# A change to a kernel

A Trainium2 kernel in Tile for eight cores. Each change is traced through the code before it is run; then its result is given, and at the end why.

## The inputs

From the reference program:

~~~python
kernel_name = 'mk_hybrid_d1_jaxref_r4_d22c1f'
~~~

The reference program's inputs, by name, type and shape, before any split over the cores:

~~~text
L0_attn_a_x: bfloat16 [4, 2048, 256]
L0_attn_a_W_q: bfloat16 [256, 256]
L0_attn_a_W_k: bfloat16 [256, 256]
L0_attn_a_W_v: bfloat16 [256, 256]
L0_attn_a_W_o: bfloat16 [256, 256]
L0_attn_a_b_o: bfloat16 [256]
L0_attn_b_time_decay: bfloat16 [256]
L0_attn_b_time_mix_k: bfloat16 [256]
L0_attn_b_time_mix_v: bfloat16 [256]
L0_attn_b_time_mix_r: bfloat16 [256]
L0_attn_b_Wk: bfloat16 [256, 256]
L0_attn_b_Wv: bfloat16 [256, 256]
L0_attn_b_Wr: bfloat16 [256, 256]
L0_attn_b_Wo: bfloat16 [256, 256]
L0_ffn_W_exp: bfloat16 [256, 1024]
L0_ffn_b_exp: bfloat16 [1024]
L0_ffn_up_weights: bfloat16 [10, 512, 2, 2]
L0_ffn_up_bias: bfloat16 [1024]
L0_ffn_down_weights: bfloat16 [10, 512, 2, 2]
L0_ffn_W_con: bfloat16 [1024, 256]
L0_ffn_b_con: bfloat16 [256]
L0_ffn_down_bias: bfloat16 [256]
~~~

## The kernel

This version passes the check below.

~~~python
import numpy as np
import concourse.bass as bass
from concourse import mybir
BF = mybir.dt.bfloat16
F32 = mybir.dt.float32
ALU = mybir.AluOpType
ACTF = mybir.ActivationFunctionType
P = 128
GROUPS = [list(range(8))]
NCH = 4
EPS = 1e-5
def input_shard_spec():
    full = ("core_a", "core_b", "hbm")
    return {
        "L0_attn_a_x": (("core_a", "core_b"), None, None),
        "L0_attn_a_W_q": (None, "hbm"),
        "L0_attn_a_W_k": (None, "hbm"),
        "L0_attn_a_W_v": (None, "hbm"),
        "L0_ffn_W_exp": (None, full),
        "L0_ffn_b_exp": (full,),
    }
class K:
    pass
def bc(ap, axis, n):
    a = ap.unsqueeze(axis)
    shape = list(a.shape)
    shape[axis] = n
    return a.to_broadcast(shape)
def kernel(tc, ins, outs):
    nc = tc.nc
    out = outs[0]
    x_d = ins["L0_attn_a_x"]
    import contextlib
    st = contextlib.ExitStack()
    with st:
        const = st.enter_context(tc.sbuf_pool(name="const", bufs=1))
        work = st.enter_context(tc.sbuf_pool(name="work", bufs=2))
        ppool = st.enter_context(tc.sbuf_pool(name="ppool", bufs=12))
        ps_s = st.enter_context(tc.psum_pool(name="ps_s", bufs=2))
        ps_o = st.enter_context(tc.psum_pool(name="ps_o", bufs=2))
        ps_p = st.enter_context(tc.psum_pool(name="ps_p", bufs=2))
        pid = nc.partition_id()
        h = nc.vector.snap(pid % 2)
        bp = nc.vector.snap(pid // 2)
        def pp(shape, dt, name):
            return ps_p.tile(shape, dt, tag="pp", name=name)
        x_sb = const.tile([P, 16, 256], BF, name="x_sb")
        xv = x_d[0].rearrange("(n p) f -> p n f", p=P)
        for c in range(NCH):
            nc.sync.dma_start(out=x_sb[:, 4 * c:4 * c + 4, :], in_=xv[:, 4 * c:4 * c + 4, :])
        wqkv = const.tile([P, 3, 2, 128], BF, name="wqkv")
        for i, n in enumerate(("q", "k", "v")):
            nc.scalar.dma_start(out=wqkv[:, i], in_=ins["L0_attn_a_W_" + n][:, :].rearrange("(f p) c -> p f c", p=P))
        wo = const.tile([P, 2, 256], BF, name="wo")
        nc.scalar.dma_start(out=wo[:], in_=ins["L0_attn_a_W_o"][:, :].rearrange("(f p) c -> p f c", p=P))
        rows = const.tile([1, 3, 256], BF, name="rows")
        nc.gpsimd.dma_start(out=rows[:, 0, :], in_=ins["L0_attn_a_b_o"][:].unsqueeze(0))
        nc.gpsimd.dma_start(out=rows[:, 1, :], in_=ins["L0_ffn_b_con"][:].unsqueeze(0))
        nc.gpsimd.dma_start(out=rows[:, 2, :], in_=ins["L0_ffn_down_bias"][:].unsqueeze(0))
        ones1 = const.tile([1, P], BF, name="ones1")
        nc.vector.memset(ones1[:], 1.0)
        identf = const.tile([P, P], F32, name="identf")
        nc.gpsimd.memset(identf[:], 1.0)
        nc.gpsimd.affine_select(out=identf[:], in_=identf[:], pattern=[[-1, P]], compare_op=ALU.is_equal, fill=0.0, base=0, channel_multiplier=1)
        ident = const.tile([P, P], BF, name="ident")
        nc.vector.tensor_copy(out=ident[:], in_=identf[:])
        pm = const.tile([P, 2], F32, name="pm")
        pmi = const.tile([P, 8, 16], F32, name="pmi")
        nc.vector.tensor_copy(out=pmi[:], in_=identf[:].rearrange("p (a c) -> p a c", c=16))
        for e in range(2):
            nc.vector.tensor_reduce(out=pm[:, e:e + 1], in_=pmi[:].rearrange("p (i e) c -> p e i c", e=2)[:, e], axis=mybir.AxisListType.XY, op=ALU.add)
        nhalf = const.tile([P, 8], F32, name="nhalf")
        nc.vector.memset(nhalf[:], -0.5)
        def ln_stats(src_blocks, tagname):
            n = len(src_blocks)
            st_ = work.tile([P, n, 6], F32, tag=tagname + "st", name=tagname + "st")
            mv = work.tile([P, n, 2], F32, tag=tagname + "mv", name=tagname + "mv")
            for i, s in enumerate(src_blocks):
                nc.vector.bn_stats(out=st_[:, i, :], in_=s)
                nc.vector.bn_aggr(out=mv[:, i, :], in_=st_[:, i, :])
            ve = work.tile([P, n], F32, tag=tagname + "ve", name=tagname + "ve")
            rs = work.tile([P, n], F32, tag=tagname + "rs", name=tagname + "rs")
            nc.gpsimd.tensor_scalar(out=ve[:], in0=mv[:, :, 1], scalar1=EPS, scalar2=None, op0=ALU.add)
            nc.gpsimd.tensor_tensor(out=rs[:], in0=ve[:], in1=nhalf[:, 0:n], op=ALU.pow)
            return mv, rs
        def ln_T(src_blocks, dst, tagname):
            n = len(src_blocks)
            mv, rs = ln_stats(src_blocks, tagname)
            xh = work.tile([P, n, 256], BF, tag=tagname + "xh", name=tagname + "xh")
            for i, s in enumerate(src_blocks):
                nc.vector.tensor_scalar(out=xh[:, i, :], in0=s, scalar1=mv[:, i, 0:1], scalar2=rs[:, i:i + 1], op0=ALU.subtract, op1=ALU.mult)
            t = pp([P, 2, n * P], BF, tagname + "tp")
            for f in range(2):
                for i in range(n):
                    nc.tensor.transpose(t[:, f, i * P:(i + 1) * P], xh[:, i, f * P:(f + 1) * P], ident[:])
            nc.vector.tensor_copy(out=dst, in_=t[:])
        KT = const.tile([P, 2048], BF, name="KT")
        VA = const.tile([P, 16, 8, 17], BF, name="VA")
        nc.gpsimd.memset(VA[:], 1.0)
        LR = const.tile([P, 16, 8], F32, name="LR")
        QT = {}
        def qkv(c):
            xT = work.tile([P, 2, 512], BF, tag="xT1", name="xT1")
            ln_T([x_sb[:, 4 * c + i, :] for i in range(4)], xT[:], "l1")
            kp = pp([P, 512], F32, "kp")
            for f in range(2):
                nc.tensor.matmul(kp[:], lhsT=wqkv[:, 1, f, :], rhs=xT[:, f, :], start=f == 0, stop=f == 1)
            nc.vector.tensor_copy(out=KT[:, 512 * c:512 * c + 512], in_=kp[:])
            qp = pp([P, 512], F32, "qp")
            for f in range(2):
                nc.tensor.matmul(qp[:], lhsT=wqkv[:, 0, f, :], rhs=xT[:, f, :], start=f == 0, stop=f == 1)
            for e in range(2):
                q = work.tile([P, 512], BF, tag="q%d" % e, name="q%d" % e)
                nc.vector.tensor_scalar(out=q[:], in0=qp[:], scalar1=pm[:, e:e + 1], scalar2=None, op0=ALU.mult)
                QT[c, e] = q
            vp = pp([P, 4, P], F32, "vp")
            for i in range(4):
                for f in range(2):
                    nc.tensor.matmul(vp[:, i, :], lhsT=xT[:, f, i * P:(i + 1) * P], rhs=wqkv[:, 2, f, :], start=f == 0, stop=f == 1)
            for i in range(4):
                nc.vector.tensor_copy(out=VA[:, 4 * c + i, :, 0:16], in_=vp[:, i, :].rearrange("p (g d) -> p g d", d=16))
        def attention(c):
            ctx = work.tile([P, 4, P], BF, tag="ctx", name="ctx")
            cv = ctx[:].rearrange("p q (i e d) -> p q e i d", e=2, d=16)
            for e in range(2):
                o = ps_o.tile([P, 4, 4, 17], F32, tag="o", name="o")
                first = True
                nkb = 4 * c + 4
                for kb in range(nkb):
                    j = max(0, kb - 4 * c)
                    n = 512 - 128 * j
                    for ip in range(2):
                        s = ps_s.tile([P, 2, 512], F32, tag="s", name="s")
                        for u in range(2):
                            i = 2 * ip + u
                            nc.tensor.matmul(s[:, u, 0:n], lhsT=KT[32 * i:32 * i + 32, kb * P:(kb + 1) * P],
                                             rhs=QT[c, e][32 * i:32 * i + 32, 128 * j:512], start=True, stop=True)
                        p = ppool.tile([P, 2, 512], BF, tag="p", name="p")
                        nc.scalar.activation(out=p[:, :, 0:n], in_=s[:, :, 0:n], func=ACTF.Exp, scale=0.25)
                        if kb >= 4 * c:
                            nc.gpsimd.affine_select(out=p[:, :, 0:P], in_=p[:, :, 0:P], pattern=[[0, 2], [1, P]],
                                                    compare_op=ALU.is_ge, fill=0.0, base=0, channel_multiplier=-1)
                        for u in range(2):
                            i = 2 * ip + u
                            for qb in range(j, 4):
                                nc.tensor.matmul(o[:, qb, i, :], lhsT=p[:, u, (qb - j) * P:(qb - j + 1) * P], rhs=VA[:, kb, 2 * i + e, :],
                                                 start=first, stop=(kb == 4 * c + qb), skip_group_check=True)
                                first = False
                lr = LR[:, 4 * c:4 * c + 4, :].rearrange("p q (i e) -> p q e i", e=2)[:, :, e]
                nc.vector.reciprocal(out=lr, in_=o[:, :, :, 16])
                for qb in range(4):
                    nc.vector.tensor_tensor(out=cv[:, qb, e], in0=o[:, qb, :, 0:16], in1=bc(lr[:, qb], 2, 16), op=ALU.mult)
            return ctx
        def allgather(dst, src):
            with tc.collective(replica_groups=GROUPS, shared_outs=[dst], sems=1) as cc:
                (recv,) = cc.sems
                inc = cc.remote_dma_broadcast_einops(dst, src, remote_sem=recv, repeat="R p f -> S p R f")
                cc.wait_inc(recv, inc, acquire=[dst])
        W = K()
        def setup_weights():
            wexp = const.tile([P, 2, P], BF, name="wexp")
            nc.sync.dma_start(out=wexp[:], in_=ins["L0_ffn_W_exp"][:, :].rearrange("(f p) c -> p f c", p=P))
            bexp = const.tile([P, 1], BF, name="bexp")
            nc.gpsimd.dma_start(out=bexp[:], in_=ins["L0_ffn_b_exp"][:].unsqueeze(1))
            wcon = const.tile([P, 8, 256], BF, name="wcon")
            nc.sync.dma_start(out=wcon[:], in_=ins["L0_ffn_W_con"][:, :].rearrange("(n p) c -> p n c", p=P))
            upb = const.tile([P, 8], BF, name="upb")
            nc.gpsimd.dma_start(out=upb[:], in_=ins["L0_ffn_up_bias"][:].rearrange("(n p) -> p n", p=P))
            wb = {}
            w3 = {}
            for nm in ("up", "down"):
                wd = ins["L0_ffn_%s_weights" % nm]
                t = const.tile([P, 7, 256], BF, name="wb_" + nm)
                src = wd[0:7, bass.ds(pid * 64, 64), :, :].rearrange("s n o i -> s (n o i)")
                nc.gpsimd.dma_start(out=t[:], in_=src.partition_broadcast(P))
                wb[nm] = t
                t3 = const.tile([P, 3, 4, 4], BF, name="w3_" + nm)
                nc.sync.dma_start(out=t3[:], in_=wd[7:10].rearrange("s (n p) o i -> p s n (o i)", p=P))
                w3[nm] = t3
            def tbuild(nm, eng, down):
                cur = identf
                for i in (reversed(range(7)) if down else range(7)):
                    s = 2 ** i
                    n = 64 // s
                    w = wb[nm][:, i, :].rearrange("p (n s o i) -> p n s o i", n=n, s=s, o=2)
                    nxt = work.tile([P, P], F32, tag="tb" + nm, name="tb" + nm)
                    m0 = work.tile([P, P], F32, tag="tm0" + nm, name="tm0" + nm)
                    m1 = work.tile([P, P], F32, tag="tm1" + nm, name="tm1" + nm)
                    y = cur[:].rearrange("p (n t s) -> p n t s", n=n, t=2)
                    for t in range(2):
                        ov = [m0, m1]
                        for k in range(2):
                            wk = w[:, :, :, k, t] if down else w[:, :, :, t, k]
                            eng.tensor_tensor(out=ov[k][:].rearrange("p (n t s) -> p n t s", n=n, t=2)[:, :, t, :], in0=wk, in1=y[:, :, k, :], op=ALU.mult)
                    eng.tensor_tensor(out=nxt[:], in0=m0[:], in1=m1[:], op=ALU.add)
                    cur = nxt
                r = const.tile([P, P], BF, name="T" + nm)
                eng.tensor_copy(out=r[:], in_=cur[:])
                return r
            Tu = tbuild("up", nc.vector, False)
            Td = tbuild("down", nc.gpsimd, True)
            def mbuild(nm):
                w3v = w3[nm]
                X = const.tile([P, 2, 2, 2, 2, 2], F32, name="X" + nm)
                M = const.tile([P, 2, 2, 2, 2, 4], F32, name="M" + nm)
                w7 = w3v[:, 0].rearrange("p (a2 a1) (o i) -> p a2 a1 o i", a2=2, o=2)
                w8 = w3v[:, 1].rearrange("p (a2 b0) (o i) -> p a2 b0 o i", a2=2, o=2)
                w9 = w3v[:, 2].rearrange("p (b1 b0) (o i) -> p b1 b0 o i", b1=2, o=2)
                for a2 in range(2):
                    for b0 in range(2):
                        for b1 in range(2):
                            nc.gpsimd.tensor_tensor(out=X[:, a2, b0, b1], in0=w7[:, a2, :, b0, :], in1=bc(w8[:, a2, b0, b1, :], 2, 2), op=ALU.mult)
                for b2_ in range(2):
                    for b1 in range(2):
                        for b0 in range(2):
                            nc.gpsimd.tensor_tensor(out=M[:, b2_, b1, b0], in0=X[:, :, b0, b1].rearrange("p a2 a1 a0 -> p a2 (a1 a0)"),
                                                    in1=bc(w9[:, b1, b0, b2_, :], 2, 4), op=ALU.mult)
                return M[:].rearrange("p a b c d e -> p (a b c) (d e)")
            Mu = mbuild("up")
            Md = mbuild("down")
            gmine = const.tile([P, 516], BF, name="gmine")
            nc.vector.memset(gmine[:, 512:516], 0.0)
            wt = pp([P, 256], BF, "wt")
            for f in range(2):
                nc.tensor.transpose(wt[:, f * P:(f + 1) * P], wexp[:, f, :], ident[:])
            wexpT = const.tile([P, 256], BF, name="wexpT")
            nc.vector.tensor_copy(out=wexpT[:], in_=wt[:])
            w1 = pp([P, 257], F32, "w1")
            nc.tensor.matmul(w1[:, 0:256], lhsT=Tu[:], rhs=wexpT[:], start=True, stop=True)
            nc.tensor.matmul(w1[:, 256:257], lhsT=Tu[:], rhs=bexp[:], start=True, stop=True)
            nc.vector.tensor_copy(out=gmine[:, 0:256], in_=w1[:, 0:256])
            nc.vector.tensor_copy(out=gmine[:, 512:513], in_=w1[:, 256:257])
            mdk = const.tile([P, 8], F32, name="mdk")
            nc.gpsimd.tensor_copy(out=mdk[:].unsqueeze(2), in_=Md[:, :, bass.ds(pid, 1)])
            z = const.tile([P, 256], F32, name="z0")
            nc.vector.tensor_scalar(out=z[:], in0=wcon[:, 0, :], scalar1=mdk[:, 0:1], scalar2=None, op0=ALU.mult)
            for b in range(1, 8):
                z2 = const.tile([P, 256], F32 if b < 7 else BF, name="z%d" % b)
                nc.vector.scalar_tensor_tensor(out=z2[:], in0=wcon[:, b, :], scalar=mdk[:, b:b + 1], in1=z[:], op0=ALU.mult, op1=ALU.add)
                z = z2
            wc = pp([P, 256], F32, "wc")
            nc.tensor.matmul(wc[:], lhsT=Td[:], rhs=z[:], start=True, stop=True)
            nc.vector.tensor_copy(out=gmine[:, 256:512], in_=wc[:])
            G = const.tile([P, 8, 516], BF, name="G")
            allgather(G[:], gmine[:])
            W.G = G
            bt = const.tile([P, 8, 8], F32, name="bt")
            nc.vector.tensor_tensor(out=bt[:], in0=Mu, in1=bc(G[:, :, 512], 1, 8), op=ALU.mult)
            bs = const.tile([P, 8], F32, name="bs")
            nc.vector.tensor_reduce(out=bs[:], in_=bt[:], axis=mybir.AxisListType.X, op=ALU.add)
            W.bup = const.tile([P, 8], F32, name="bup")
            nc.vector.tensor_tensor(out=W.bup[:], in0=bs[:], in1=upb[:], op=ALU.add)
            W.up = const.tile([P, 2, 1024], BF, name="Wup")
            for g in range(2):
                D = const.tile([P, 8, 4, P], BF, tag="D", name="D")
                for bi in range(8):
                    for bo in range(4):
                        nc.gpsimd.tensor_scalar(out=D[:, bi, bo, :], in0=ident[:], scalar1=Mu[:, 4 * g + bo, bi:bi + 1], scalar2=None, op0=ALU.mult)
                for f in range(2):
                    wp_ = pp([P, 512], F32, "wpp")
                    for bi in range(8):
                        nc.tensor.matmul(wp_[:], lhsT=G[:, bi, f * P:(f + 1) * P], rhs=D[:, bi], start=bi == 0, stop=bi == 7)
                    nc.vector.tensor_copy(out=W.up[:, f, 512 * g:512 * g + 512], in_=wp_[:])
            W.brow = const.tile([1, 2, 256], BF, name="brow")
            nc.vector.tensor_copy(out=W.brow[:], in_=rows[:, 1:3, :])
        def setup_rwkv():
            raw = const.tile([P, 3, 2, 256], BF, name="raw")
            for i, n in enumerate(("Wr", "Wv", "Wo")):
                nc.sync.dma_start(out=raw[:, i], in_=ins["L0_attn_b_" + n][:, :].rearrange("(f p) c -> p f c", p=P))
            cols = const.tile([P, 3, 2], BF, name="cols")
            for i, n in enumerate(("time_decay", "time_mix_v", "time_mix_r")):
                nc.gpsimd.dma_start(out=cols[:, i], in_=ins["L0_attn_b_" + n][:].rearrange("(f p) -> p f", p=P))
            rT = const.tile([P, 2, 256], BF, name="rT")
            oT = const.tile([P, 2, 256], BF, name="oT")
            for dst, i in ((rT, 0), (oT, 2)):
                t = pp([P, 2, 256], BF, "rwT")
                for f in range(2):
                    for g in range(2):
                        nc.tensor.transpose(t[:, f, g * P:(g + 1) * P], raw[:, i, g, f * P:(f + 1) * P], ident[:])
                nc.vector.tensor_copy(out=dst[:], in_=t[:])
            vo = const.tile([P, 2, 256], F32, name="vo")
            t = pp([P, 2, 256], F32, "vo_ps")
            for f in range(2):
                for m in range(2):
                    nc.tensor.matmul(t[:, f, :], lhsT=raw[:, 1, m, f * P:(f + 1) * P], rhs=oT[:, m, :], start=m == 0, stop=m == 1)
            nc.vector.tensor_copy(out=vo[:], in_=t[:])
            mixf = const.tile([P, 2, 2, 2], F32, name="mixf")
            nc.vector.tensor_copy(out=mixf[:, 0], in_=cols[:, 1:3])
            nc.vector.tensor_scalar(out=mixf[:, 1], in0=cols[:, 1:3], scalar1=-1.0, scalar2=1.0, op0=ALU.mult, op1=ALU.add)
            W.xp = const.tile([P, 2, 2, 512], BF, name="Wxp")
            for a in range(2):
                for f in range(2):
                    nc.vector.tensor_scalar(out=W.xp[:, a, f, 0:256], in0=rT[:, f, :], scalar1=mixf[:, a, 1, f:f + 1], scalar2=None, op0=ALU.mult)
                    nc.vector.tensor_scalar(out=W.xp[:, a, f, 256:512], in0=vo[:, f, :], scalar1=mixf[:, a, 0, f:f + 1], scalar2=0.5, op0=ALU.mult, op1=ALU.mult)
            td = const.tile([P, 2], F32, name="td")
            nc.scalar.activation(out=td[:], in_=cols[:, 0], func=ACTF.Exp)
            dec = const.tile([P, 2], F32, name="dec")
            nc.scalar.activation(out=dec[:], in_=td[:], func=ACTF.Exp, scale=-1.0)
            W.d = const.tile([P, 2, 256], F32, name="dB")
            W.dp = const.tile([P, 2, 257], F32, name="dP")
            zero = const.tile([P, 256], F32, name="zeros")
            nc.vector.memset(zero[:], 0.0)
            nc.vector.memset(W.dp[:, :, 0:1], 1.0)
            for f in range(2):
                nc.vector.tensor_scalar(out=W.d[:, f, :], in0=zero[:], scalar1=dec[:, f:f + 1], scalar2=None, op0=ALU.add)
                nc.vector.tensor_tensor_scan(out=W.dp[:, f, 1:257], data0=W.d[:, f, :], data1=zero[:], initial=1.0, op0=ALU.mult, op1=ALU.add)
            W.S = const.tile([P, 2, 2], F32, name="Sst")
            nc.vector.memset(W.S[:], 0.0)
        def ffn(xin, tag, out_dt):
            xT = work.tile([P, 2, 256], BF, tag="fT", name="fT")
            ln_T([xin[:, t, :] for t in range(2)], xT[:], "l2")
            hpre = work.tile([P, 8, 256], F32, tag="hpre", name="hpre")
            for g in range(4):
                hp = pp([P, 2, 256], F32, "hp")
                for u in range(2):
                    hb = 2 * g + u
                    for f in range(2):
                        nc.tensor.matmul(hp[:, u, :], lhsT=W.up[:, f, hb * P:(hb + 1) * P], rhs=xT[:, f, :], start=f == 0, stop=f == 1)
                nc.vector.tensor_tensor(out=hpre[:, 2 * g:2 * g + 2, :], in0=hp[:], in1=bc(W.bup[:, 2 * g:2 * g + 2], 2, 256), op=ALU.add)
            gT = work.tile([P, 8, 256], BF, tag="gT", name="gT")
            nc.scalar.activation(out=gT[:], in_=hpre[:], func=ACTF.Gelu)
            yp = pp([P, 2, 256], F32, "yp")
            for t in range(2):
                for hb in range(8):
                    nc.tensor.matmul(yp[:, t, :], lhsT=gT[:, hb, t * P:(t + 1) * P], rhs=W.G[:, hb, 256:512], start=hb == 0, stop=False)
                for r in range(2):
                    nc.tensor.matmul(yp[:, t, :], lhsT=ones1[:], rhs=W.brow[:, r, :], start=False, stop=r == 1)
            xo = work.tile([P, 2, 256], out_dt, tag=tag, name=tag)
            nc.vector.tensor_tensor(out=xo[:], in0=yp[:], in1=xin[:], op=ALU.add)
            return xo
        def post(c, ctx):
            call = work.tile([P, 8, 512], BF, tag="big", name="call")
            allgather(call[:], ctx[:].rearrange("p q c -> p (q c)"))
            co = work.tile([P, 1, 2, 1, 256], BF, tag="co", name="co")
            cvw = call[:].rearrange("p (r s) (hh c) -> p r s hh c", s=2, hh=2)
            nc.vector.tensor_copy(out=co[:], in_=cvw[:, bass.ds(bp, 1), :, bass.ds(h, 1), :])
            cT = pp([P, 2, 256], BF, "cT")
            for s in range(2):
                for t in range(2):
                    nc.tensor.transpose(cT[:, s, t * P:(t + 1) * P], co[:, 0, s, 0, t * P:(t + 1) * P], ident[:])
            cTs = work.tile([P, 2, 256], BF, tag="cTs", name="cTs")
            nc.vector.tensor_copy(out=cTs[:], in_=cT[:])
            ap = pp([P, 2, 256], F32, "ap")
            for t in range(2):
                for s in range(2):
                    nc.tensor.matmul(ap[:, t, :], lhsT=cTs[:, s, t * P:(t + 1) * P], rhs=wo[:, s, :], start=s == 0, stop=False)
                nc.tensor.matmul(ap[:, t, :], lhsT=ones1[:], rhs=rows[:, 0, :], start=False, stop=True)
            x1 = work.tile([P, 2, 256], F32, tag="x1", name="x1")
            nc.vector.tensor_tensor(out=x1[:].unsqueeze(1), in0=ap[:].unsqueeze(1), in1=x_sb[:, 4 * c:4 * c + 4, :].rearrange("p (hh t) f -> p hh t f", hh=2)[:, bass.ds(h, 1)], op=ALU.add)
            x2 = ffn(x1, "x2", F32)
            xT = work.tile([P, 2, 256], BF, tag="rT3", name="rT3")
            ln_T([x2[:, t, :] for t in range(2)], xT[:], "l2")
            sc = work.tile([P, 2, 257], F32, tag="sc", name="sc")
            nc.vector.memset(sc[:, :, 0:1], 0.0)
            for f in range(2):
                nc.vector.tensor_tensor_scan(out=sc[:, f, 1:257], data0=W.d[:, f, :], data1=xT[:, f, :], initial=0.0, op0=ALU.mult, op1=ALU.add)
            E = work.tile([P, 2], F32, tag="E", name="E")
            nc.vector.tensor_copy(out=E[:], in_=sc[:, :, 256])
            Ea = work.tile([P, 8, 2], F32, tag="Ea", name="Ea")
            allgather(Ea[:], E[:])
            E2t = work.tile([P, 1, 2, 2], F32, tag="E2", name="E2")
            nc.vector.tensor_copy(out=E2t[:], in_=Ea[:].rearrange("p (r s) f -> p r s f", s=2)[:, bass.ds(bp, 1)])
            E2 = E2t[:, 0]
            tmp = work.tile([P, 2], F32, tag="ctmp", name="ctmp")
            nc.vector.tensor_tensor(out=tmp[:], in0=W.dp[:, :, 256], in1=W.S[:, 0, :], op=ALU.mult)
            nc.vector.tensor_tensor(out=W.S[:, 1, :], in0=tmp[:], in1=E2[:, 0], op=ALU.add)
            car = work.tile([P, 1, 2], F32, tag="car", name="car")
            nc.vector.tensor_copy(out=car[:], in_=W.S[:, bass.ds(h, 1), :])
            tmp2 = work.tile([P, 2], F32, tag="ctmp2", name="ctmp2")
            nc.vector.tensor_tensor(out=tmp2[:], in0=W.dp[:, :, 256], in1=W.S[:, 1, :], op=ALU.mult)
            nc.vector.tensor_tensor(out=W.S[:, 0, :], in0=tmp2[:], in1=E2[:, 1], op=ALU.add)
            pv = work.tile([P, 2, 256], BF, tag="pv", name="pv")
            for f in range(2):
                nc.vector.scalar_tensor_tensor(out=pv[:, f, :], in0=W.dp[:, f, 0:256], scalar=car[:, 0, f:f + 1], in1=sc[:, f, 0:256], op0=ALU.mult, op1=ALU.add)
            x3 = work.tile([P, 2, 256], F32, tag="x3", name="x3")
            for t in range(2):
                rp = pp([P, 512], F32, "rp")
                for f in range(2):
                    nc.tensor.matmul(rp[:], lhsT=xT[:, f, t * P:(t + 1) * P], rhs=W.xp[:, 0, f, :], start=f == 0, stop=False)
                for f in range(2):
                    nc.tensor.matmul(rp[:], lhsT=pv[:, f, t * P:(t + 1) * P], rhs=W.xp[:, 1, f, :], start=False, stop=f == 1)
                th = work.tile([P, 256], F32, tag="th", name="th")
                nc.scalar.activation(out=th[:], in_=rp[:, 0:256], func=ACTF.Tanh, scale=0.5)
                u = work.tile([P, 256], F32, tag="u", name="u")
                nc.vector.scalar_tensor_tensor(out=u[:], in0=th[:], scalar=1.0, in1=rp[:, 256:512], op0=ALU.add, op1=ALU.mult)
                nc.vector.tensor_tensor(out=x3[:, t, :], in0=u[:], in1=x2[:, t, :], op=ALU.add)
            x4 = ffn(x3, "x4", BF)
            ev = work.tile([P, 8, 512], BF, tag="big", name="ev")
            allgather(ev[:], x4[:].rearrange("p t c -> p (t c)"))
            for bb in range(4):
                ov = out[bb, 512 * c:512 * c + 512, :].rearrange("(r t p) f -> p r t f", r=2, t=2)
                for r in range(2):
                    eng = nc.sync
                    eng.dma_start(out=ov[:, r], in_=ev[:, 2 * bb + r, :].rearrange("p (t f) -> p t f", t=2))
        qkv(0)
        ctxs = {0: attention(0)}
        setup_weights()
        setup_rwkv()
        for c in range(1, NCH):
            qkv(c)
            ctxs[c] = attention(c)
            post(c - 1, ctxs[c - 1])
        post(NCH - 1, ctxs[NCH - 1])
~~~

## The check

Each version is built for the chip and then run in the instruction-level simulator with its race detector on. The run must end, and the outputs must be finite and agree with the reference within bounds. A version can fail by a data race, a semaphore race, a deadlock, NaN or inf, wrong values, a read of memory that it has not written, or a refusal by the build. The simulator fills memory that was never written with NaN and refuses most reads of bytes that still belong to an earlier tile. Tile gives a tile its slot at its first write; tiles of one tag take their slots in the order in which the code first writes them, while other ready work may be reordered; a deadlock over slots is found when the kernel is built. The race detector takes semaphore waits and drains, with what follows from them, as order. Queue order serves between TensorE's matmuls and transposes, except in the row-tile case below; on another engine it does not order a compute instruction's write after an earlier compute instruction's read, whatever the distance. It also counts as data races, when nothing orders them, two engines on one PSUM bank and 32-partition quadrant, reads included; two matmuls from different row tiles of one tiling mode into one bank and quadrant; and two Pool instructions in which different Q7 cores both read or both write the same 16 partitions, the cores being counted from each operand's start partition. A wait on an engine's compute instruction covers its earlier compute instructions. Most reads of SBUF or PSUM bytes last written under another tensor's name are refused, padding included.

## Change 1, to the kernel above

~~~diff
--- before.py
+++ after.py
@@ -37,10 +37,11 @@
         work = st.enter_context(tc.sbuf_pool(name="work", bufs=2))
         ppool = st.enter_context(tc.sbuf_pool(name="ppool", bufs=12))
         ps_s = st.enter_context(tc.psum_pool(name="ps_s", bufs=2))
-        ps_o = st.enter_context(tc.psum_pool(name="ps_o", bufs=2))
+        ps_o = st.enter_context(tc.psum_pool(name="ps_o", bufs=1))
         ps_p = st.enter_context(tc.psum_pool(name="ps_p", bufs=2))
         pid = nc.partition_id()
         h = nc.vector.snap(pid % 2)
+        pidv = pid
         bp = nc.vector.snap(pid // 2)
         def pp(shape, dt, name):
             return ps_p.tile(shape, dt, tag="pp", name=name)
@@ -54,9 +55,9 @@
         wo = const.tile([P, 2, 256], BF, name="wo")
         nc.scalar.dma_start(out=wo[:], in_=ins["L0_attn_a_W_o"][:, :].rearrange("(f p) c -> p f c", p=P))
         rows = const.tile([1, 3, 256], BF, name="rows")
-        nc.gpsimd.dma_start(out=rows[:, 0, :], in_=ins["L0_attn_a_b_o"][:].unsqueeze(0))
-        nc.gpsimd.dma_start(out=rows[:, 1, :], in_=ins["L0_ffn_b_con"][:].unsqueeze(0))
-        nc.gpsimd.dma_start(out=rows[:, 2, :], in_=ins["L0_ffn_down_bias"][:].unsqueeze(0))
+        nc.sync.dma_start(out=rows[:, 0, :], in_=ins["L0_attn_a_b_o"][:].unsqueeze(0))
+        nc.sync.dma_start(out=rows[:, 1, :], in_=ins["L0_ffn_b_con"][:].unsqueeze(0))
+        nc.sync.dma_start(out=rows[:, 2, :], in_=ins["L0_ffn_down_bias"][:].unsqueeze(0))
         ones1 = const.tile([1, P], BF, name="ones1")
         nc.vector.memset(ones1[:], 1.0)
         identf = const.tile([P, P], F32, name="identf")
@@ -64,11 +65,9 @@
         nc.gpsimd.affine_select(out=identf[:], in_=identf[:], pattern=[[-1, P]], compare_op=ALU.is_equal, fill=0.0, base=0, channel_multiplier=1)
         ident = const.tile([P, P], BF, name="ident")
         nc.vector.tensor_copy(out=ident[:], in_=identf[:])
-        pm = const.tile([P, 2], F32, name="pm")
-        pmi = const.tile([P, 8, 16], F32, name="pmi")
-        nc.vector.tensor_copy(out=pmi[:], in_=identf[:].rearrange("p (a c) -> p a c", c=16))
-        for e in range(2):
-            nc.vector.tensor_reduce(out=pm[:, e:e + 1], in_=pmi[:].rearrange("p (i e) c -> p e i c", e=2)[:, e], axis=mybir.AxisListType.XY, op=ALU.add)
+        pm = const.tile([P, 4], F32, name="pm")
+        for e in range(4):
+            nc.vector.tensor_reduce(out=pm[:, e:e + 1], in_=identf[:].rearrange("p (g e c) -> p e g c", e=4, c=16)[:, e], axis=mybir.AxisListType.XY, op=ALU.add)
         nhalf = const.tile([P, 8], F32, name="nhalf")
         nc.vector.memset(nhalf[:], -0.5)
         def ln_stats(src_blocks, tagname):
@@ -109,9 +108,11 @@
             qp = pp([P, 512], F32, "qp")
             for f in range(2):
                 nc.tensor.matmul(qp[:], lhsT=wqkv[:, 0, f, :], rhs=xT[:, f, :], start=f == 0, stop=f == 1)
-            for e in range(2):
+            qs = work.tile([P, 512], BF, tag="qs", name="qs")
+            nc.vector.tensor_copy(out=qs[:], in_=qp[:])
+            for e in range(4):
                 q = work.tile([P, 512], BF, tag="q%d" % e, name="q%d" % e)
-                nc.vector.tensor_scalar(out=q[:], in0=qp[:], scalar1=pm[:, e:e + 1], scalar2=None, op0=ALU.mult)
+                nc.vector.tensor_scalar(out=q[:], in0=qs[:], scalar1=pm[:, e:e + 1], scalar2=None, op0=ALU.mult)
                 QT[c, e] = q
             vp = pp([P, 4, P], F32, "vp")
             for i in range(4):
@@ -121,35 +122,36 @@
                 nc.vector.tensor_copy(out=VA[:, 4 * c + i, :, 0:16], in_=vp[:, i, :].rearrange("p (g d) -> p g d", d=16))
         def attention(c):
             ctx = work.tile([P, 4, P], BF, tag="ctx", name="ctx")
-            cv = ctx[:].rearrange("p q (i e d) -> p q e i d", e=2, d=16)
-            for e in range(2):
-                o = ps_o.tile([P, 4, 4, 17], F32, tag="o", name="o")
-                first = True
-                nkb = 4 * c + 4
+            cv = ctx[:].rearrange("p q (g e d) -> p q e g d", e=4, d=16)
+            nkb = 4 * c + 4
+            for e in range(4):
+                o = ps_o.tile([P, 2, 512], F32, tag="o", name="o")
+                ov = o[:, :, 0:136].rearrange("p l (q g d) -> p l q g d", q=4, g=2)
                 for kb in range(nkb):
                     j = max(0, kb - 4 * c)
                     n = 512 - 128 * j
-                    for ip in range(2):
-                        s = ps_s.tile([P, 2, 512], F32, tag="s", name="s")
-                        for u in range(2):
-                            i = 2 * ip + u
-                            nc.tensor.matmul(s[:, u, 0:n], lhsT=KT[32 * i:32 * i + 32, kb * P:(kb + 1) * P],
-                                             rhs=QT[c, e][32 * i:32 * i + 32, 128 * j:512], start=True, stop=True)
-                        p = ppool.tile([P, 2, 512], BF, tag="p", name="p")
-                        nc.scalar.activation(out=p[:, :, 0:n], in_=s[:, :, 0:n], func=ACTF.Exp, scale=0.25)
-                        if kb >= 4 * c:
-                            nc.gpsimd.affine_select(out=p[:, :, 0:P], in_=p[:, :, 0:P], pattern=[[0, 2], [1, P]],
-                                                    compare_op=ALU.is_ge, fill=0.0, base=0, channel_multiplier=-1)
-                        for u in range(2):
-                            i = 2 * ip + u
-                            for qb in range(j, 4):
-                                nc.tensor.matmul(o[:, qb, i, :], lhsT=p[:, u, (qb - j) * P:(qb - j + 1) * P], rhs=VA[:, kb, 2 * i + e, :],
-                                                 start=first, stop=(kb == 4 * c + qb), skip_group_check=True)
-                                first = False
-                lr = LR[:, 4 * c:4 * c + 4, :].rearrange("p q (i e) -> p q e i", e=2)[:, :, e]
-                nc.vector.reciprocal(out=lr, in_=o[:, :, :, 16])
-                for qb in range(4):
-                    nc.vector.tensor_tensor(out=cv[:, qb, e], in0=o[:, qb, :, 0:16], in1=bc(lr[:, qb], 2, 16), op=ALU.mult)
+                    s = ps_s.tile([P, 2, 512], F32, tag="s", name="s")
+                    for g in range(2):
+                        nc.tensor.matmul(s[:, g, 0:n], lhsT=KT[64 * g:64 * g + 64, kb * P:(kb + 1) * P],
+                                         rhs=QT[c, e][64 * g:64 * g + 64, 128 * j:512], start=True, stop=True)
+                    p = ppool.tile([P, 2, 512], BF, tag="p", name="p")
+                    nc.scalar.activation(out=p[:, :, 0:n], in_=s[:, :, 0:n], func=ACTF.Exp, scale=0.25)
+                    if kb >= 4 * c:
+                        nc.gpsimd.affine_select(out=p[:, :, 0:P], in_=p[:, :, 0:P], pattern=[[0, 2], [1, P]],
+                                                compare_op=ALU.is_ge, fill=0.0, base=0, channel_multiplier=-1)
+                    for g in range(2):
+                        for qb in range(j, 4):
+                            for l in range(2):
+                                nc.tensor.matmul(ov[:, l, qb, g, :], lhsT=p[64 * l:64 * l + 64, g, (qb - j) * P:(qb - j + 1) * P],
+                                                 rhs=VA[64 * l:64 * l + 64, kb, 4 * g + e, :],
+                                                 start=(kb == 0 and g == 0 and qb == 0), stop=(kb == 4 * c + qb), skip_group_check=True)
+                oh = work.tile([P, 136], F32, tag="oh", name="oh")
+                nc.vector.tensor_copy(out=oh[:], in_=o[:, 1, 0:136])
+                os_ = work.tile([P, 4, 2, 17], F32, tag="os", name="os")
+                nc.vector.tensor_tensor(out=os_[:].rearrange("p q g d -> p (q g d)"), in0=o[:, 0, 0:136], in1=oh[:], op=ALU.add)
+                lr = LR[:, 4 * c:4 * c + 4, :].rearrange("p q (g e) -> p q e g", e=4)[:, :, e]
+                nc.vector.reciprocal(out=lr, in_=os_[:, :, :, 16])
+                nc.vector.tensor_tensor(out=cv[:, :, e], in0=os_[:, :, :, 0:16], in1=bc(lr, 3, 16), op=ALU.mult)
             return ctx
         def allgather(dst, src):
             with tc.collective(replica_groups=GROUPS, shared_outs=[dst], sems=1) as cc:
@@ -161,18 +163,18 @@
             wexp = const.tile([P, 2, P], BF, name="wexp")
             nc.sync.dma_start(out=wexp[:], in_=ins["L0_ffn_W_exp"][:, :].rearrange("(f p) c -> p f c", p=P))
             bexp = const.tile([P, 1], BF, name="bexp")
-            nc.gpsimd.dma_start(out=bexp[:], in_=ins["L0_ffn_b_exp"][:].unsqueeze(1))
+            nc.sync.dma_start(out=bexp[:], in_=ins["L0_ffn_b_exp"][:].unsqueeze(1))
             wcon = const.tile([P, 8, 256], BF, name="wcon")
             nc.sync.dma_start(out=wcon[:], in_=ins["L0_ffn_W_con"][:, :].rearrange("(n p) c -> p n c", p=P))
             upb = const.tile([P, 8], BF, name="upb")
-            nc.gpsimd.dma_start(out=upb[:], in_=ins["L0_ffn_up_bias"][:].rearrange("(n p) -> p n", p=P))
+            nc.sync.dma_start(out=upb[:], in_=ins["L0_ffn_up_bias"][:].rearrange("(n p) -> p n", p=P))
             wb = {}
             w3 = {}
             for nm in ("up", "down"):
                 wd = ins["L0_ffn_%s_weights" % nm]
                 t = const.tile([P, 7, 256], BF, name="wb_" + nm)
                 src = wd[0:7, bass.ds(pid * 64, 64), :, :].rearrange("s n o i -> s (n o i)")
-                nc.gpsimd.dma_start(out=t[:], in_=src.partition_broadcast(P))
+                nc.sync.dma_start(out=t[:], in_=src.partition_broadcast(P))
                 wb[nm] = t
                 t3 = const.tile([P, 3, 4, 4], BF, name="w3_" + nm)
                 nc.sync.dma_start(out=t3[:], in_=wd[7:10].rearrange("s (n p) o i -> p s n (o i)", p=P))
@@ -218,8 +220,7 @@
                 return M[:].rearrange("p a b c d e -> p (a b c) (d e)")
             Mu = mbuild("up")
             Md = mbuild("down")
-            gmine = const.tile([P, 516], BF, name="gmine")
-            nc.vector.memset(gmine[:, 512:516], 0.0)
+            g1m = const.tile([P, 258], BF, name="g1m")
             wt = pp([P, 256], BF, "wt")
             for f in range(2):
                 nc.tensor.transpose(wt[:, f * P:(f + 1) * P], wexp[:, f, :], ident[:])
@@ -228,39 +229,43 @@
             w1 = pp([P, 257], F32, "w1")
             nc.tensor.matmul(w1[:, 0:256], lhsT=Tu[:], rhs=wexpT[:], start=True, stop=True)
             nc.tensor.matmul(w1[:, 256:257], lhsT=Tu[:], rhs=bexp[:], start=True, stop=True)
-            nc.vector.tensor_copy(out=gmine[:, 0:256], in_=w1[:, 0:256])
-            nc.vector.tensor_copy(out=gmine[:, 512:513], in_=w1[:, 256:257])
+            nc.vector.tensor_copy(out=g1m[:, 0:256], in_=w1[:, 0:256])
+            nc.vector.tensor_copy(out=g1m[:, 256:258].bitcast(F32), in_=w1[:, 256:257])
+            G1 = const.tile([P, 8, 258], BF, name="G1")
+            allgather(G1[:], g1m[:])
             mdk = const.tile([P, 8], F32, name="mdk")
-            nc.gpsimd.tensor_copy(out=mdk[:].unsqueeze(2), in_=Md[:, :, bass.ds(pid, 1)])
+            nc.vector.tensor_copy(out=mdk[:].unsqueeze(2), in_=Md[:, :, bass.ds(pidv, 1)])
+            muk = const.tile([P, 1, 8], F32, name="muk")
+            nc.vector.tensor_copy(out=muk[:], in_=Mu[:, bass.ds(pidv, 1), :])
+            ubk = const.tile([P, 1], F32, name="ubk")
+            nc.vector.tensor_copy(out=ubk[:], in_=upb[:, bass.ds(pidv, 1)])
             z = const.tile([P, 256], F32, name="z0")
             nc.vector.tensor_scalar(out=z[:], in0=wcon[:, 0, :], scalar1=mdk[:, 0:1], scalar2=None, op0=ALU.mult)
             for b in range(1, 8):
-                z2 = const.tile([P, 256], F32 if b < 7 else BF, name="z%d" % b)
+                z2 = const.tile([P, 256], F32 if b < 7 else BF, tag="z%d" % (b % 2 if b < 7 else 7), name="z%d" % b)
                 nc.vector.scalar_tensor_tensor(out=z2[:], in0=wcon[:, b, :], scalar=mdk[:, b:b + 1], in1=z[:], op0=ALU.mult, op1=ALU.add)
                 z = z2
+            g2m = const.tile([P, 514], BF, name="g2m")
             wc = pp([P, 256], F32, "wc")
             nc.tensor.matmul(wc[:], lhsT=Td[:], rhs=z[:], start=True, stop=True)
-            nc.vector.tensor_copy(out=gmine[:, 256:512], in_=wc[:])
-            G = const.tile([P, 8, 516], BF, name="G")
-            allgather(G[:], gmine[:])
-            W.G = G
-            bt = const.tile([P, 8, 8], F32, name="bt")
-            nc.vector.tensor_tensor(out=bt[:], in0=Mu, in1=bc(G[:, :, 512], 1, 8), op=ALU.mult)
-            bs = const.tile([P, 8], F32, name="bs")
+            nc.vector.tensor_copy(out=g2m[:, 256:512], in_=wc[:])
+            D = const.tile([P, 8, P], BF, name="D")
+            for bi in range(8):
+                nc.gpsimd.tensor_scalar(out=D[:, bi, :], in0=ident[:], scalar1=muk[:, 0, bi:bi + 1], scalar2=None, op0=ALU.mult)
+            wp_ = pp([P, 2, P], F32, "wpp")
+            for f in range(2):
+                for bi in range(8):
+                    nc.tensor.matmul(wp_[:, f, :], lhsT=G1[:, bi, f * P:(f + 1) * P], rhs=D[:, bi, :], start=bi == 0, stop=bi == 7)
+            nc.vector.tensor_copy(out=g2m[:, 0:256], in_=wp_[:].rearrange("p f c -> p (f c)"))
+            bt = const.tile([P, 8], F32, name="bt")
+            nc.vector.tensor_tensor(out=bt[:], in0=muk[:, 0, :], in1=G1[:, :, 256:258].bitcast(F32)[:, :, 0], op=ALU.mult)
+            bs = const.tile([P, 1], F32, name="bs")
             nc.vector.tensor_reduce(out=bs[:], in_=bt[:], axis=mybir.AxisListType.X, op=ALU.add)
-            W.bup = const.tile([P, 8], F32, name="bup")
-            nc.vector.tensor_tensor(out=W.bup[:], in0=bs[:], in1=upb[:], op=ALU.add)
-            W.up = const.tile([P, 2, 1024], BF, name="Wup")
-            for g in range(2):
-                D = const.tile([P, 8, 4, P], BF, tag="D", name="D")
-                for bi in range(8):
-                    for bo in range(4):
-                        nc.gpsimd.tensor_scalar(out=D[:, bi, bo, :], in0=ident[:], scalar1=Mu[:, 4 * g + bo, bi:bi + 1], scalar2=None, op0=ALU.mult)
-                for f in range(2):
-                    wp_ = pp([P, 512], F32, "wpp")
-                    for bi in range(8):
-                        nc.tensor.matmul(wp_[:], lhsT=G[:, bi, f * P:(f + 1) * P], rhs=D[:, bi], start=bi == 0, stop=bi == 7)
-                    nc.vector.tensor_copy(out=W.up[:, f, 512 * g:512 * g + 512], in_=wp_[:])
+            nc.vector.tensor_tensor(out=g2m[:, 512:514].bitcast(F32), in0=bs[:], in1=ubk[:], op=ALU.add)
+            G2 = const.tile([P, 8, 514], BF, name="G2")
+            allgather(G2[:], g2m[:])
+            W.G = G2
+            W.bup = G2[:, :, 512:514].bitcast(F32)[:, :, 0]
             W.brow = const.tile([1, 2, 256], BF, name="brow")
             nc.vector.tensor_copy(out=W.brow[:], in_=rows[:, 1:3, :])
         def setup_rwkv():
@@ -269,7 +274,7 @@
                 nc.sync.dma_start(out=raw[:, i], in_=ins["L0_attn_b_" + n][:, :].rearrange("(f p) c -> p f c", p=P))
             cols = const.tile([P, 3, 2], BF, name="cols")
             for i, n in enumerate(("time_decay", "time_mix_v", "time_mix_r")):
-                nc.gpsimd.dma_start(out=cols[:, i], in_=ins["L0_attn_b_" + n][:].rearrange("(f p) -> p f", p=P))
+                nc.sync.dma_start(out=cols[:, i], in_=ins["L0_attn_b_" + n][:].rearrange("(f p) -> p f", p=P))
             rT = const.tile([P, 2, 256], BF, name="rT")
             oT = const.tile([P, 2, 256], BF, name="oT")
             for dst, i in ((rT, 0), (oT, 2)):
@@ -315,7 +320,7 @@
                 for u in range(2):
                     hb = 2 * g + u
                     for f in range(2):
-                        nc.tensor.matmul(hp[:, u, :], lhsT=W.up[:, f, hb * P:(hb + 1) * P], rhs=xT[:, f, :], start=f == 0, stop=f == 1)
+                        nc.tensor.matmul(hp[:, u, :], lhsT=W.G[:, hb, f * P:(f + 1) * P], rhs=xT[:, f, :], start=f == 0, stop=f == 1)
                 nc.vector.tensor_tensor(out=hpre[:, 2 * g:2 * g + 2, :], in0=hp[:], in1=bc(W.bup[:, 2 * g:2 * g + 2], 2, 256), op=ALU.add)
             gT = work.tile([P, 8, 256], BF, tag="gT", name="gT")
             nc.scalar.activation(out=gT[:], in_=hpre[:], func=ACTF.Gelu)
~~~

### Trace

1. The hunks, in order.
- `ps_o` goes from `bufs=2` to `bufs=1`; `pidv = pid` is added.
- The three `rows` DMAs move from gpsimd to sync.
- `pm` becomes [P,4], reduced straight from `identf`; `pmi` goes.
- In `qkv`, a bf16 `qs` copy and four masked q tiles, tags q0..q3.
- In `attention`, four e passes of two 64-row groups; `o` is [P,2,512] F32; PV is split over key halves l; new tiles `oh` and `os_`.
- `bexp`, `upb`, `wb_*` and `cols` DMAs move to sync.
- `gmine`/`G` become `g1m`/`G1` (258 wide) and `g2m`/`G2` (514 wide), with two allgathers.
- `mdk`, `muk` and `ubk` are read on vector at `pidv`; the z tiles share tags; `D` shrinks; `W.up` goes.
- `ffn` takes its up weights from `W.G[:, hb, f*P:...]`.

2. PSUM space. `s` is 2*512*4 = 4096 bytes, 2 banks, times 2 slots = 4 banks. `o` is also 2 banks, times 1 slot = 2. The `pp` tiles reach at most 2 KiB ([P,2,512] bf16, [P,512] F32), times 2 = 2. The sum is 8 banks exactly, so it fits.

3. Does one slot of `o` cause a cycle? Pass e=0 ends with `oh` reading `o[:, 1, 0:136]` and `os_` reading `o[:, 0, 0:136]`. Both need only PV of e=0. Pass e=1 writes `o` after that release; its score matmuls and Exps use other slots. Twelve `p` slots are consumed by PV in the order written. PV of e=1 waits on vector, and vector waits on nothing of e=1. No cycle.

4. Row tiles. Scores use rows 0-63 for g=0 into `s[:, 0]` and rows 64-127 for g=1 into `s[:, 1]`, which are separate banks. PV uses rows 64l.. into `ov[:, l]`, and l steps 512 F32 = 2048 bytes, one bank. Does any bank receive two row tiles? Bank l of `o` only ever takes row tile 64l, and bank g of `s` only row tile 64g, including on slot reuse. No different-row-tile pair meets in a bank.

5. Accumulation flags. `start=(kb == 0 and g == 0 and qb == 0)`. At kb=0, `j = max(0, -4c)` = 0 for every c, so qb=0 occurs; l=0 starts bank 0 and l=1 starts bank 1, each as that bank's first matmul. The Trainium skill (PSUM) says first_mm clears the whole bank's bits in the quadrants written, and later matmuls overwrite where the bit is clear. At (g=0,qb=1) the bits are clear, so it overwrites; at kb=1 every column adds. Columns 17*(2qb+g) are disjoint up to 136. For c=1, kb=6: j=2, qb=2,3, which adds only to blocks still open. Correct.

6. Do the two halves sum properly? Keys 0-63 land in l=0 and 64-127 in l=1; `lhsT` and `rhs` are both sliced at 64l. `oh` copies one half to SBUF, then `tensor_tensor` takes `o[:, 0]` from PSUM and `oh` from SBUF: one PSUM input, legal. The last PV matmul is kb=4c+3, g=1, qb=3, l=1, issued after the last l=0 one, so the wait for `oh` covers all writes to both banks. Does vector collide with the next TensorE write? That needs the slot released, which is after the `os_` add.

7. Heads. `identf` viewed `(g e c)` has g=2, e=4, c=16. The XY sum over [2,16] gives 1 for partition p where (p//16)%4 == e. KT rows 64g..64g+63 hold heads 4g..4g+3, and masking leaves 4g+e. `VA[:, kb, 4 * g + e, :]` matches. `cv` as `(g e d)` puts head 4g+e at column 64g+16e. For e=3, g=1 that is 112..127, the last head. `LR` as `(g e)` gives [P,4,2]. `qs` rounds to bf16 before a 0/1 multiply; the result equals the former rounding after it.

8. The final multiply is now one instruction: out [P,4,2,16], `bc(lr, 3, 16)` [P,4,2,16], in0 [P,4,2,16]. Is the rank too high? Three free dimensions are written on each operand. The Trainium skill lists the tensor_tensor layout as three 3-D patterns, and its SBUF page takes partitions by a separate channel count. Output steps 128,64,1; LR steps 8,4,0. It fits if the three dims are free dims, which the separate channel count supports.

9. DMAs moved to sync. None casts, accumulates or gathers: all destinations are bf16, as the same-typed input loads on sync are. `wb_*` has 128*7 runs of 512 bytes over 16 engines, far below 65,535; `upb` has 1024 two-byte runs. A source may repeat. Is `pid` usable on sync and vector? `nc.vector.snap(pid % 2)` evaluates it on vector. For sync no printed line shows the form of `nc.partition_id()`; it served gpsimd unsnapped and vector within an expression, so it is not bound to one engine.

10. Bitcasts. `g1m[:, 256:258].bitcast(F32)` starts at byte 512 and is one F32, [P,1], as `w1[:, 256:257]`. In `G1` block stride 258 bf16 = 129 F32; in `G2` 514 = 257 F32. All are multiples of 4 bytes. `W.bup` becomes an AP [P,8] of step 257, sliced `2g:2g+2`: valid.

11. Are the gathered sources fully written? `g1m`: 0:256 and 256:258, which is all 258. `g2m`: 256:512 from `wc`, 0:256 from `wp_`, 512:514 from the bias add: all 514. No memset is needed now that the padding is gone. Both gathered tiles have their own const slots, and each core issues G1 then G2, the latter depending on G1 through `wp_`. No crossed order between cores.

12. Values. Old `W.up[:, f, hb*P+n]` was the sum over bi of G^T times ident*Mu[:, hb, bi]. Core pid now uses `muk = Mu[:, pid, :]`, so `G2[:, hb, f*P+n]` holds core hb's block, as `ffn` reads. Mu comes from `wd[7:10]`, equal on all cores. Bias: sum over bi of muk times `G1` bias, plus `upb[:, pid]`, gathered in the same order. `W.G[:, hb, 256:512]` still holds the down weights.

13. `wp_` has two groups in one bank, f=0 complete before f=1's start clears bits; data stays. z tags: b=1 takes z1, b=2 takes z0 after b=1's read of the first z, b=3 takes z1 after b=2's read; b=7 has z7 and is bf16. Each write waits only for an earlier step, so nothing circles.

14. SBUF. Additions: q2, q3, qs at 2*1024 each, `oh` and `os_` at about 1 KiB each pair, G1 4128, G2 8224. Removals: G 8256, Wup 4096, D 8192 to 2048, several 1 KiB z tiles. The total falls.

15. Weighing. No fault was established. The riskiest new access is PV from two row tiles into one `o` tile, closed by `ov = o[:, :, 0:136]` with l stepping a whole bank. Residual doubt lies in `pid` on the sync queue and in the three-free-dim multiply. The forecast is a pass.

Verdict before the run: it passes the check (chance of passing: 84 in 100).

### Result

The version produced NaN or inf.

~~~text
concourse.bass_interp.WorkerFailure: Worker process crashed during simulation: 6 (exit code 1), 8 (exit code 1)
Worker 6 raised bass_rust.NonfiniteError: g1m_665 has 1 nan elements, 0.0030281007751937986%
(The other workers' errors are in this exception's `raised`, and on stderr.)
~~~

## Trying a fix

The message says that `g1m` on worker 6 holds one NaN; what worker 8 raised is not shown, likely the same. The share counts bf16 elements: 1 / (128*258) = 0.0030281 %. The change stores the fp32 bias through `g1m[:, 256:258].bitcast(F32)`. Its low 16 mantissa bits then stand alone as a bf16 element, and the bf16 `allgather(G1[:], g1m[:])` takes them as a value. Such bits read as NaN in 254 of 65536 patterns, about 0.5 expected per core over 128 partitions, though the fp32 bias is finite. `g2m[:, 512:514].bitcast(F32)` repeats the slip. Both columns must hold true bf16 values while the gather reads them as bf16. A rounded value plus its bf16 remainder keeps widths 258 and 514, and more precision than one bf16; receivers add the two.

~~~diff
--- before.py
+++ after.py
@@ -231,5 +231,6 @@
             nc.tensor.matmul(w1[:, 256:257], lhsT=Tu[:], rhs=bexp[:], start=True, stop=True)
             nc.vector.tensor_copy(out=g1m[:, 0:256], in_=w1[:, 0:256])
-            nc.vector.tensor_copy(out=g1m[:, 256:258].bitcast(F32), in_=w1[:, 256:257])
+            nc.vector.tensor_copy(out=g1m[:, 256:257], in_=w1[:, 256:257])
+            nc.vector.tensor_tensor(out=g1m[:, 257:258], in0=w1[:, 256:257], in1=g1m[:, 256:257], op=ALU.subtract)
             G1 = const.tile([P, 8, 258], BF, name="G1")
             allgather(G1[:], g1m[:])
@@ -259,12 +260,18 @@
             nc.vector.tensor_copy(out=g2m[:, 0:256], in_=wp_[:].rearrange("p f c -> p (f c)"))
             bt = const.tile([P, 8], F32, name="bt")
-            nc.vector.tensor_tensor(out=bt[:], in0=muk[:, 0, :], in1=G1[:, :, 256:258].bitcast(F32)[:, :, 0], op=ALU.mult)
+            b1g = const.tile([P, 8], F32, name="b1g")
+            nc.vector.tensor_tensor(out=b1g[:], in0=G1[:, :, 256], in1=G1[:, :, 257], op=ALU.add)
+            nc.vector.tensor_tensor(out=bt[:], in0=muk[:, 0, :], in1=b1g[:], op=ALU.mult)
             bs = const.tile([P, 1], F32, name="bs")
             nc.vector.tensor_reduce(out=bs[:], in_=bt[:], axis=mybir.AxisListType.X, op=ALU.add)
-            nc.vector.tensor_tensor(out=g2m[:, 512:514].bitcast(F32), in0=bs[:], in1=ubk[:], op=ALU.add)
+            bu = const.tile([P, 1], F32, name="bu")
+            nc.vector.tensor_tensor(out=bu[:], in0=bs[:], in1=ubk[:], op=ALU.add)
+            nc.vector.tensor_copy(out=g2m[:, 512:513], in_=bu[:])
+            nc.vector.tensor_tensor(out=g2m[:, 513:514], in0=bu[:], in1=g2m[:, 512:513], op=ALU.subtract)
             G2 = const.tile([P, 8, 514], BF, name="G2")
             allgather(G2[:], g2m[:])
             W.G = G2
-            W.bup = G2[:, :, 512:514].bitcast(F32)[:, :, 0]
+            W.bup = const.tile([P, 8], F32, name="bup")
+            nc.vector.tensor_tensor(out=W.bup[:], in0=G2[:, :, 512], in1=G2[:, :, 513], op=ALU.add)
             W.brow = const.tile([1, 2, 256], BF, name="brow")
             nc.vector.tensor_copy(out=W.brow[:], in_=rows[:, 1:3, :])
~~~

Every column of `g1m` and `g2m` now holds a finite bf16 number: the rounded bias and its small remainder. All 258 and 514 columns are still written, and both gathers stay. The subtraction from `w1` has one PSUM input. The new tiles `b1g`, `bu` and `bup` take little SBUF. The sum restores the bias to well below one bf16 rounding. What remains is a fault later in the run, which the NaN stopped from showing; the trace found none. Chance of passing: 88 in 100.

The patched version passed the check.

The run confirms that no NaN or inf is left and that the outputs agree; the patched version was not run on a chip. The tries' "Both columns must hold true bf16 values" is a rule of the check only, and that `allgather(G1[:], g1m[:])` set it off is likely, not stated. The patch only quiets the check, giving up the bias's exact F32 bits. The `g2m` hunk was not tested alone.

## Why change 1 failed

The deciding rule is that finiteness is judged over the source that a gather such as this one reads, in the type of the view through which it is read, BF16 here; that type is read off the message's element count. Before the change, `gmine[:, 512:513]` received a value cast to BF16 and the rest of the padding was 0.0, so no column held half a word.

On a chip only the checker objects: the gather declares no cast, both ends view the same bytes as F32, and the Trainium skill (DMA) calls the default operation a memcpy.

The trace in hindsight. Step 10 stopped short: its arithmetic is true, but it closed the bitcasts with "All are multiples of 4 bytes" and "valid", checking only alignment and strides. It assumed that raw F32 bytes may sit in a tile declared BF16 and be sent as BF16. Step 11 then asked of the contents only whether all 258 and 514 columns were written, not what values those columns hold in the type of the view through which the gather reads them.

The printed code showed the ingredients: `g1m = const.tile([P, 258], BF, name="g1m")`, a bitcast write, then `allgather(G1[:], g1m[:])` without a bitcast, under a check that forbids NaN or inf. With 128 partitions on eight cores a hit was probable.

Step 15 ranked PV on two row tiles as the riskiest access and named only `pid` and the multiply as residual doubts. The patched version keeps all three and passes.

To carry over. When a change packs F32 values by bitcast into a BF16 tile that is then moved under its BF16 type, check what each half-word reads as in that type: the low half can be NaN or inf to a finiteness check, though the bytes are sound.
